# A change to a kernel

A Trainium2 kernel in raw Bass. Each change is traced through the code before it is run; then its result is given, and at the end why.

## The inputs

From the reference program:

~~~python
kernel_name = 'mk_hybrid_d2_jaxref_r8_5ebb2f'
~~~

The reference program's inputs, by name, type and shape:

~~~text
L0_attn_a_x: float32 [4, 512, 128]
L0_attn_a_w_qkv: float32 [128, 384]
L0_attn_a_b_qkv: float32 [384]
L0_attn_a_w_out: float32 [128, 128]
L0_attn_a_b_out: float32 [128]
L0_attn_a_w1_rpe: float32 [1, 32]
L0_attn_a_b1_rpe: float32 [32]
L0_attn_a_w2_rpe: float32 [32, 16]
L0_attn_a_b2_rpe: float32 [16]
L0_attn_b_Wq: float32 [128, 128]
L0_attn_b_Wk: float32 [128, 128]
L0_attn_b_Wv: float32 [128, 128]
L0_attn_b_Wo: float32 [128, 128]
L0_attn_b_bo: float32 [128]
L0_attn_b_gamma: float32 [128]
L0_attn_b_beta: float32 [128]
L0_ffn_gate_w: float32 [8, 128]
L0_ffn_w1: float32 [8, 128, 512]
L0_ffn_w2: float32 [8, 512, 128]
L1_attn_a_w_in: float32 [128, 512]
L1_attn_a_conv_w: float32 [256, 1, 4]
L1_attn_a_conv_b: float32 [256]
L1_attn_a_w_xproj: float32 [256, 32]
L1_attn_a_w_dt: float32 [256, 256]
L1_attn_a_b_dt: float32 [256]
L1_attn_a_A_log: float32 [256, 16]
L1_attn_a_D: float32 [256]
L1_attn_a_w_out: float32 [256, 128]
L1_attn_a_ln_g: float32 [128]
L1_attn_a_ln_b: float32 [128]
L1_attn_b_Wq: float32 [128, 128]
L1_attn_b_Wk: float32 [128, 128]
L1_attn_b_Wv: float32 [128, 128]
L1_attn_b_Wb: float32 [128, 4]
L1_attn_b_conv_q: float32 [128, 1, 4]
L1_attn_b_conv_k: float32 [128, 1, 4]
L1_attn_b_conv_v: float32 [128, 1, 4]
L1_attn_b_g: float32 [32]
L1_attn_b_Wo: float32 [128, 128]
L1_ffn_gate_weight: float32 [32, 128]
L1_ffn_gate_bias: float32 [32]
L1_ffn_w_gate: float32 [32, 128, 64]
L1_ffn_w_up: float32 [32, 128, 64]
L1_ffn_w_down: float32 [32, 64, 128]
L1_ffn_shared_w_gate: float32 [128, 64]
L1_ffn_shared_w_up: float32 [128, 64]
L1_ffn_shared_w_down: float32 [64, 128]
L1_ffn_anchor_w_gate: float32 [16, 128, 32]
L1_ffn_anchor_w_up: float32 [16, 128, 32]
L1_ffn_anchor_w_down: float32 [16, 32, 128]
~~~

## The kernel

This version passes the check below. Parts that the changes do not touch are left out, as marked.

~~~python
from contextlib import ExitStack
import concourse.bass as bass
from concourse import mybir
F32 = mybir.dt.float32
F32R = mybir.dt.float32r
BF16 = mybir.dt.bfloat16
I32 = mybir.dt.int32
ALU = mybir.AluOpType
ACT = mybir.ActivationFunctionType
AX_X = mybir.AxisListType.X
P = 128
B, T, D = 4, 512, 128
# ... lines 13 to 16 left out
class Core:
    def __init__(self, nc, ctx):
# ... lines 19 to 23 left out
        self.ident = self.sb("ident", [P, P])
        self.ident16 = self.sb("ident16", [P, P], BF16)
        self.eps = self.sb("eps", [P, 1])
        self.bank = [ctx.enter_context(nc.psum_tensor(f"bank{i}", [P, 512], F32)) for i in range(8)]
    def sb(self, name, shape, dt=F32, ctx=None):
        return (ctx or self.ctx).enter_context(self.nc.sbuf_tensor(name, shape, dt))
# ... lines 30 to 51 left out
def bcast(ap, *dims):
    return bass.AP(ap.tensor, ap.offset, [ap.ap[0], *dims])
class Norm:
# ... lines 55 to 66 left out
    def statistics(self, dve, link, src):
        for j in range(NT):
            last = dve.bn_stats(self.stats[:, j, :], src[:, j, :])
# ... lines 70 to 81 left out
    def normalise(self, dve, link):
# ... lines 83 to 85 left out
        for j in range(NT):
            dve.tensor_scalar(k.xn[:, j, :], k.x[:, j, :], self.mv[:, j, 0:1], self.rstd[:, j:j + 1],
                              ALU.subtract, ALU.mult).then_inc(self.xn_ready, 1)
    def tensor(self, pe, src=None, ready=None):
        k = self.k
        src = k.xn if src is None else src
        ready = self.xn_ready if ready is None else ready
        for g in range(B):
            pe.wait_ge(ready, 4 * (g + 1))
            for j in range(4):
                last = pe.transpose(k.bank[g][:, j * P:(j + 1) * P], src[:, 4 * g + j, :], k.ident[:])
            last.then_inc(self.turned, 1)
    def scalar_copy(self, act):
        k = self.k
        for g in range(B):
            act.wait_ge(self.turned, g + 1)
            act.activation(k.xnT[:, g * T:(g + 1) * T], k.bank[g][:], ACT.Copy).then_inc(self.xnT_ready, 1)
def layer_attention(k, tag, w_qkv, b_qkv, w_out, b_out, w1_rpe, b1_rpe, w2_rpe, b2_rpe):
    nc = k.nc
    HID, H = w2_rpe.shape
    HD = D // H
    PARTS = 8
    LIVE = 6 * HD
# ... lines 109 to 114 stand in the diff
    VW = 32
    STEPS = 8
    LAG = 11
    LAST = GROUPS * STEPS
    RING1, RING2, NPT, NSLOT = 3, 3, 8, 3
    PRODUCTS = [(0, 0), (0, 1), (1, 0), (1, 1), (0, 2), (2, 0)]
    with ExitStack() as ctx:
        def sb(name, shape, dt=F32):
            return k.sb(f"{tag}_{name}", shape, dt, ctx)
        def sem(name):
            return k.sem(f"{tag}_{name}")
        norm = Norm(k, tag, ctx)
        wqkv = sb("wqkv", [D, 3 * D])
        wout = sb("wout", [D, D])
        bqkv = sb("bqkv", [P, 3 * D])
        bout = sb("bout", [P, D])
        w1c = sb("w1c", [HID, 1])
        b1c = sb("b1c", [HID, 1])
# ... lines 133 to 149 stand in the diff
        part = sb("part", [P, 2, 3, NT, D], BF16)
        stack = sb("stack", [P, NSLOT, 2, TPB, GH, PARTS, HD], BF16)
        qkT = sb("qkT", [P, NSLOT, 2, 2, T], BF16)
        qmT = sb("qmT", [P, 2, 2, T], BF16)
        neg = sb("neg", [P, 2, T])
        nmax = sb("nmax", [P, 2, 2, TPB, 2])
        mrest = sb("mrest", [P, TPB, 2])
        probT = sb("probT", [P, NPT, T])
        rel = probT[0:HID, 0:2, :].rearrange("p a t -> p (a t)")
        mag = probT[0:HID, 2:4, :].rearrange("p a t -> p (a t)")
        curve = rel[0:H]
# ... lines 161 to 166 stand in the diff
        loaded_bias, loaded_parts = [sem("loaded_bias0"), sem("loaded_bias1")], [sem("loaded_parts0"), sem("loaded_parts1")]
        order, pool_order, act_order = sem("order"), sem("pool_order"), sem("act_order")
        rel_ready, curve_turned, curve_ready, curve_split, curve_stored = (
            sem("rel_ready"), sem("curve_turned"), sem("curve_ready"), sem("curve_split"), sem("curve_stored"))
        turn_ready, ident_ready, reversed_done, xnR_ready = sem("turn_ready"), sem("ident_ready"), sem("reversed"), sem("xnR_ready")
        side_ready, logd = sem("side_ready"), sem("logd")
        qkv_done, qkv_ready, parts_made = sem("qkv_done"), sem("qkv_ready"), sem("parts_made")
        stacked, v1_ready, turned, copied, m_ready = sem("stacked"), sem("v1_ready"), sem("parts_turned"), sem("copied"), sem("m_ready")
        scored, biased, scored_back, exped = sem("scored"), sem("biased"), sem("scored_back"), sem("exped")
        mixed, mixT_ready, mix_back, o_ready = sem("mixed"), sem("mixT_ready"), sem("mix_back"), sem("o_ready")
        o_turned, oT_ready, projected, added, x_ready = sem("o_turned"), sem("oT_ready"), sem("projected"), sem("added"), sem("x_ready")
        FIRST, END = -STEPS, (GROUPS - 1) * STEPS + 2 * LAG + 1
        turn_at = {}
        for step in range(FIRST, END):
            n, r = step // STEPS, step % STEPS
            what = {1: (n - 1, 1, True), 3: (n + 1, 0, False), 5: (n, 0, True), 7: (n + 1, 1, False)}.get(r)
            if what and 0 <= what[0] < GROUPS:
                turn_at[step] = what
        turn_place = {what: place for place, what in enumerate(turn_at.values())}
        def turns_before(step):
            return sum(at < step for at in turn_at)
        def group_at(step, lag):
            n, r = (step - lag) // STEPS, (step - lag) % STEPS
            return n if r == 0 and 0 <= n < GROUPS else None
        block = ctx.enter_context(nc.Block())
        @block.sync
        def _(sp):
            sp.dma_start(w1c[:], w1_rpe.rearrange("a h -> h a"), allow_slow_non_contiguous=True).then_inc(loaded_r, 16)
            sp.dma_start(b1c[:], b1_rpe.rearrange("(h a) -> h a", a=1)).then_inc(loaded_r, 16)
            sp.dma_start(w2[:], w2_rpe).then_inc(loaded_r, 16)
            sp.dma_start(b2c[:], b2_rpe.rearrange("(h a) -> h a", a=1)).then_inc(loaded_r, 16)
            sp.dma_start(wqkv[:], w_qkv).then_inc(loaded_w, 16)
            sp.dma_start(bqkv[:], b_qkv.partition_broadcast(P)).then_inc(loaded_w, 16)
            sp.dma_start(wout[:], w_out).then_inc(loaded_w, 16)
# ... lines 201 to 221 stand in the diff
            link = Link(pool, pool_order)
            pool.iota(rel, [[1, SPAN]], base=1 - T, channel_multiplier=0, allow_small_or_imprecise_dtypes=True).then_inc(rel_ready, 1)
            link(pool.memset(turn[:], 0.0))
            pool.affine_select(out=turn[:], in_=turn[:], compare_op=ALU.not_equal, fill=1.0, base=1 - P, pattern=[[1, P]], channel_multiplier=1)\
                .then_inc(turn_ready, 1)
            link(pool.memset(stack[:], 0.0))
            for slot in range(NSLOT):
                link(pool.memset(stack[:, slot, 1, :, :, PARTS - 2:PARTS, 0], 1.0))
            link(pool.memset(v1[:], 0.0))
            for slot in range(2):
                link(pool.memset(v1[:, slot, :, :, HD:HD + 1], 1.0))
            pool.wait_ge(loaded_w, 64)
            pool.wait_ge(norm.xn_ready, NT)
            pool.tensor_tensor(k.x[:], k.x[:], bcast(bout[:, 0:1], (0, NT), (1, D)), ALU.add).then_inc(x_ready, 1)
            def split(b):
                tiles = slice(b * TPB, (b + 1) * TPB)
                pool.wait_ge(qkv_ready, (b + 1) * TPB)
                for s in range(2):
                    whole, left = rest[:, 0, :, :], rest[:, 1, :, :]
                    link(pool.tensor_copy(whole, qk[:, tiles, s, :]))
                    for i in range(3):
                        last = pool.tensor_copy(part[:, s, i, tiles, :], whole if i == 0 else left)
                        link(last)
                        if i < 2:
                            link(pool.tensor_tensor(left, whole if i == 0 else left, part[:, s, i, tiles, :], ALU.subtract))
                pool.sem_inc(parts_made, 1)
            pool.wait_ge(parts_made, 2)
            for n in range(GROUPS + 1):
                if 0 < n < B:
                    split(n)
                if n < GROUPS:
                    g, b = n // B, n % B
                    tiles, columns = slice(b * TPB, (b + 1) * TPB), slice(g * GH * HD, (g + 1) * GH * HD)
                    if n >= NSLOT:
                        pool.wait_ge(turned, turn_place[n - NSLOT, 1, True] + 1)
                    for s in range(2):
                        for r, pair in enumerate(PRODUCTS):
                            last = pool.tensor_copy(stack[:, n % NSLOT, s, :, :, r, :], part[:, s, pair[s], tiles, columns].rearrange("p j (h d) -> p j h d", d=HD))
                    last.then_inc(stacked, 1)
                if n:
                    g, b = (n - 1) // B, (n - 1) % B
                    tiles, columns = slice(b * TPB, (b + 1) * TPB), slice(g * GH * HD, (g + 1) * GH * HD)
                    pool.wait_ge(qkv_ready, (b + 1) * TPB)
                    if n >= 3:
                        pool.wait_ge(mixed, (n - 2) * TPB)
                    pool.tensor_copy(v1[:, (n - 1) % 2, :, :, 0:HD], v[:, tiles, columns].rearrange("p j (h d) -> p j h d", d=HD)).then_inc(v1_ready, 1)
        @block.scalar
# ... lines 269 to 275 stand in the diff
            act.wait_ge(loaded_r, 64)
            link(act.activation(mag, mag, ACT.Relu, bias=b1c[:, 0:1], scale=w1c[:, 0:1]))
            norm.scalar_copy(act)
            for i in range(2):
# ... lines 280 to 286 stand in the diff
                bank = k.bank[7][:].bitcast(BF16)
                if maxima:
                    act.activation(qmT[:, n % 2, hp, :], bank[:, 0:T], ACT.Copy).then_inc(copied, 1)
                else:
                    act.activation(qkT[:, n % NSLOT, hp, :, :].rearrange("p s t -> p (s t)"), bank, ACT.Copy).then_inc(copied, 1)
            def exp(u):
                act.wait_ge(scored_back, u + 1)
                if u >= NPT:
                    act.wait_ge(mixed, (u - NPT) // GH + 1)
                act.activation(probT[:, u % NPT, :], k.bank[3 + u % RING2][:], ACT.Exp).then_inc(exped, 1)
            for step in range(FIRST, END):
                if step in turn_at:
                    copy_turn(step)
                if 0 <= step - LAG < LAST:
                    exp(2 * (step - LAG))
                    exp(2 * (step - LAG) + 1)
                n = group_at(step, 2 * LAG - 1)
                if n is not None:
                    act.wait_ge(mixed, (n + 1) * TPB)
                    if n >= 2:
                        act.wait_ge(mix_back, n - 1)
                    act.activation(mixT[:, n % 2, :], k.bank[6][:], ACT.Copy).then_inc(mixT_ready, 1)
            for g in range(B):
                act.wait_ge(o_turned, g + 1)
                act.activation(oT[:, g * T:(g + 1) * T], k.bank[g][:], ACT.Copy).then_inc(oT_ready, 1)
        @block.vector
        def _(dve):
# ... lines 314 to 317 left out
            link(dve.tensor_scalar(side, rel, 0.0, 2.0, ALU.is_ge, ALU.mult))
            link(dve.tensor_scalar(side, side, -1.0, None, ALU.add))
            dve.wait_ge(logd, 1)
            dve.tensor_tensor(mag, mag, side, ALU.mult).then_inc(side_ready, 1)
# ... lines 322 to 324 left out
                dve.tensor_copy(xnR[:, g * T:(g + 1) * T], k.bank[4 + g][:]).then_inc(xnR_ready, 1)
            def split_first_batch():
                dve.wait_ge(qkv_ready, TPB)
                for s in range(2):
                    left = rest[:, s, :, :]
                    for i in range(3):
                        src = qk[:, 0:TPB, s, :] if i == 0 else left
                        last = dve.tensor_copy(part[:, s, i, 0:TPB, :], src)
                        if i < 2:
                            link(last)
                            link(dve.tensor_tensor(left, src, part[:, s, i, 0:TPB, :], ALU.subtract))
                    last.then_inc(parts_made, 1)
            dve.wait_ge(loaded_w, 64)
            dve.wait_ge(norm.turned, B)
            for t in range(NT):
                dve.wait_ge(qkv_done, t + 1)
                ps = k.bank[4 + t % 4]
                dve.tensor_tensor(v[:, t, :], ps[:, 2 * D:3 * D], bqkv[:, 2 * D:3 * D], ALU.add)
                if t == 0:
                    link(dve.tensor_scalar(bqkv[:, 0:D], bqkv[:, 0:D], SCALE, None, ALU.mult))
                dve.scalar_tensor_tensor(qk[:, t, 0, :], ps[:, 0:D], SCALE, bqkv[:, 0:D], ALU.mult, ALU.add)
# ... lines 346 to 352 stand in the diff
                n, r, e = u // (2 * STEPS), u // 2 % STEPS, u % 2
                hp, j = r // TPB, r % TPB
                dve.wait_ge(scored, u + 1)
                if u >= 2:
                    dve.wait_ge(biased, u - 1)
                first = bcast(bias[:, n // B % 2, 2 * hp + e, T - P + j * P:T - P + j * P + 1], (-P, TPB), (1, P))
                dve.tensor_tensor_reduce(out=neg[:, u % 2, :].rearrange("p (c i) -> p c i", i=P), in0=k.bank[u % RING1][:].rearrange("p (c i) -> p c i", i=P),
                                         in1=first, scale=-1.0, scalar=3e38, op0=ALU.add, op1=ALU.min,
                                         accum_out=nmax[:, n % 2, hp, j, e:e + 1]).then_inc(biased, 1)
            def lay_maxima(n, hp):
                dve.wait_ge(biased, (2 * n + hp + 1) * STEPS)
                if n or hp:
                    dve.wait_ge(m_ready, 2 * n + hp)
                src, slots = nmax[:, n % 2, hp, :, :], stack[:, n % NSLOT, 0, :, 2 * hp:2 * hp + 2, :, 0]
                link(dve.tensor_copy(slots[:, :, :, PARTS - 2], src))
                link(dve.tensor_tensor(mrest[:], src, slots[:, :, :, PARTS - 2], ALU.subtract))
                dve.tensor_copy(slots[:, :, :, PARTS - 1], mrest[:]).then_inc(m_ready, 1)
            for step in range(END):
                n, r = step // STEPS, step % STEPS
                if step < LAST:
                    if r == 0 and n % B == 0:
                        dve.wait_ge(loaded_bias[n // B % 2], 16 * (n // B // 2 + 1))
# ... lines 375 to 381 left out
                if n is not None:
# ... lines 383 to 386 left out
                    ov = k.bank[7][:].rearrange("p (j h d) -> p j h d", h=GH, d=VW)
                    link(dve.reciprocal(rsum[:], ov[:, :, :, HD]))
                    dst = o[:, b * TPB:(b + 1) * TPB, g * GH * HD:(g + 1) * GH * HD].rearrange("p j (h d) -> p j h d", d=HD)
                    dve.tensor_tensor(dst, ov[:, :, :, 0:HD], rsum[:].unsqueeze(3).to_broadcast([P, TPB, GH, HD]), ALU.mult).then_inc(o_ready, 1)
# ... lines 391 to 393 left out
                xb = k.x[:, g * TPB:(g + 1) * TPB, :].rearrange("p j d -> p (j d)")
                dve.tensor_tensor(xb, xb, k.bank[4 + g][:], ALU.add).then_inc(added, 1)
        @block.tensor
        def _(pe):
            pe.wait_ge(act_order, 1)
            for i in range(2):
                pe.matmul(k.bank[4 + i][0:H, :], w2[:], mag[:, i * T:(i + 1) * T], start=True, stop=True).then_inc(curve_turned, 1)
            norm.tensor(pe)
            pe.wait_ge(curve_ready, 2)
            pe.wait_ge(turn_ready, 1)
            for g in range(B):
                for j in range(TPB):
                    last = pe.matmul(k.bank[4 + g][:, j * P:(j + 1) * P], k.xn[:, g * TPB + j, :], turn[:], start=True, stop=True)
                last.then_inc(reversed_done, 1)
            pe.wait_ge(loaded_w, 64)
            for t in range(NT):
                pe.wait_ge(norm.xnT_ready, t // TPB + 1)
                pe.wait_ge(xnR_ready, max(t // TPB, min(t, 3)) + 1)
                if t >= 4:
                    pe.wait_ge(qkv_ready, t - 3)
# ... lines 414 to 420 stand in the diff
                if maxima:
                    pe.wait_ge(m_ready, 2 * n + hp + 1)
                else:
                    pe.wait_ge(stacked, n + 1)
                if place:
                    pe.wait_ge(copied, place)
                backs = sum(group_at(at, 2 * LAG) is not None for at in range(step))
                if backs:
                    pe.wait_ge(o_ready, backs)
                bank = k.bank[7][:].bitcast(BF16)
                for s in range(1 if maxima else 2):
                    for j in range(TPB):
                        last = pe.transpose(bank[:, s * T + j * P:s * T + (j + 1) * P],
                                            stack[:, n % NSLOT, s, j, 2 * hp:2 * hp + 2, :, :].rearrange("p h r d -> p (h r d)"), k.ident16[:])
                last.then_inc(turned, 1)
            def score(step):
                n, r = step // STEPS, step % STEPS
                hp, j = r // TPB, r % TPB
                if j == 0:
                    pe.wait_ge(copied, turn_place[n, hp, False] + 1)
                for e in range(2):
                    u, rows = 2 * step + e, slice(64 * e, 64 * e + LIVE)
                    if u >= RING1:
                        pe.wait_ge(biased, u - RING1 + 1)
                    pe.matmul(k.bank[u % RING1][:], qkT[rows, n % NSLOT, hp, 0, j * P:(j + 1) * P], qkT[rows, n % NSLOT, hp, 1, :],
                              start=True, stop=True).then_inc(scored, 1)
            def score_back(at):
                n, r = at // STEPS, at % STEPS
                c, hp = r // 2, r % 2
# ... lines 450 to 466 stand in the diff
                    pe.wait_ge(v1_ready, n + 1)
                    if n:
                        pe.wait_ge(mixT_ready, n)
                for h in range(GH):
                    last = pe.matmul(k.bank[6][VW * h:VW * (h + 1), :], v1[:, n % 2, c, h, :], probT[:, (n * 2 * STEPS + GH * c + h) % NPT, :],
                                     start=(c == 0), stop=(c == TPB - 1), tile_position=(0, VW * h))
                last.then_inc(mixed, 1)
            for step in range(FIRST, END):
                if 0 <= step < LAST:
                    score(step)
                if step in turn_at:
                    turn_parts(step)
                if 0 <= step - LAG < LAST:
                    score_back(step - LAG)
                for c in range(TPB):
                    n = group_at(step, LAG + 3 + 2 * c)
                    if n is not None:
                        mix(n, c)
                n = group_at(step, 2 * LAG)
                if n is not None:
                    pe.wait_ge(mixT_ready, n + 1)
# ... lines 488 to 490 left out
                    for j in range(TPB):
                        last = pe.transpose(k.bank[7][:, j * P:(j + 1) * P], mixT[:, n % 2, j * P:(j + 1) * P], k.ident[:])
                    last.then_inc(mix_back, 1)
            pe.wait_ge(o_ready, GROUPS)
            for g in range(B):
                for j in range(TPB):
                    last = pe.transpose(k.bank[g][:, j * P:(j + 1) * P], o[:, g * TPB + j, :], k.ident[:])
# ... lines 498 to 503 left out
def layer_moe_experts(k, tag, gate_w, w1, w2):
# ... lines 505 to 509 left out
    R = B * E
    assert CAP == P and CAP % 8 == 0 and E % 2 == 0 and FT == B
    with ExitStack() as ctx:
        def sb(name, shape, dt=F32):
            return k.sb(f"{tag}_{name}", shape, dt, ctx)
# ... lines 515 to 526 left out
        rows = sb("rows", [R, 2, T])
# ... lines 528 to 557 left out
        def _(sp):
            sp.dma_start(gw[:], gate_w).then_inc(loaded_gw, 16)
            sp.sem_inc(w_used, 2)
            with sp.Fori(0, E // 2) as i:
                for s in range(2):
                    sp.wait_ge(w_used, i * 2 + s + 1)
                    sp.dma_start(w1s[:, s, :], w1[bass.ds(i * 2 + s, 1), :, :].rearrange("e d f -> d (e f)")).then_inc(loaded_w[s], 16)
                    sp.dma_start(w2s[:, s, :, :], w2[bass.ds(i * 2 + s, 1), :, :].rearrange("e (t p) d -> p (e t) d", p=P))\
                        .then_inc(loaded_w[s], 16)
        @block.gpsimd
        def _(pool):
# ... lines 569 to 573 left out
            for i in range(2):
                pool.wait_ge(part_made, i + 1)
                pool.tensor_tensor(left[:], k.xn[:] if i == 0 else left[:], xpart[:, i, :, :], ALU.subtract).then_inc(part_taken, 1)
            pool.wait_ge(slots_ready, 1)
            with pool.Fori(0, E // 2) as i:
                for s in range(2):
                    pool.wait_ge(pick_used, i * 2 + s + 1)
                    pool.tensor_copy(own[:, s, :], slots[:, bass.ds(i * 2 + s, 1), :].rearrange("p e j -> p (e j)")).then_inc(own_ready, 1)
# ... lines 582 to 588 left out
        def _(act):
# ... lines 590 to 592 left out
            act.activation(xpart[:, 0, :, :], k.xn[:], ACT.Copy).then_inc(part_made, 1)
            act.wait_ge(shifted, 1)
            act.activation(probs[:], probs[:], ACT.Exp).then_inc(exped, 1)
            for i in range(2):
                act.wait_ge(part_taken, i + 1)
                act.activation(xpart[:, i + 1, :, :], left[:], ACT.Copy).then_inc(part_made, 1)
            act.activation(table[:], k.eps[:], ACT.Gelu)
            with act.Fori(0, E // 2) as i:
                for s in range(2):
# ... lines 602 to 604 left out
                    act.activation(xin[:], k.bank[0][:], ACT.Copy).then_inc(xin_copied, 1)
# ... lines 606 to 611 left out
        def _(dve):
# ... lines 613 to 625 left out
            dve.tensor_tensor(probs[:], logits, bcast(lmax[:, 0:1], (1, NT), (0, E)), ALU.subtract).then_inc(shifted, 1)
# ... lines 627 to 633 left out
            link(dve.tensor_copy(rows[:, 0, :], k.bank[6][0:R, :]))
            for r in range(CAP // 8):
                link(dve.max(best[:], rows[:, r % 2, :]))
                link(dve.match_replace(rows[:, 1 - r % 2, :], best[:], rows[:, r % 2, :], -1.0))
            link(dve.tensor_scalar(chosen[:], rows[:, (CAP // 8) % 2, :], 0.0, None, ALU.is_lt))
# ... lines 639 to 645 left out
            with dve.Fori(0, E // 2) as i:
                for s in range(2):
                    e = i * 2 + s
                    dve.tensor_copy(gate[:], gates[:, bass.ds(e, 1), :].rearrange("p e j -> p (e j)")).then_inc(gate_ready, 1)
# ... lines 650 to 664 left out
        def _(pe):
            norm.tensor(pe)
            pe.wait_ge(loaded_gw, 16)
            pe.transpose(k.bank[4][:, 0:E], gw[:], k.ident[0:E, 0:E]).then_inc(gwT_turned, 1)
# ... lines 669 to 677 left out
            for j in range(TPB):
                last = pe.transpose(k.bank[6][0:R, j * P:(j + 1) * P], probs[:, j * B:(j + 1) * B, :].rearrange("p n e -> p (n e)"), k.ident[:])
            last.then_inc(rows_turned, 1)
            pe.wait_ge(slot_ready, 1)
            for j in range(TPB):
                last = pe.transpose(k.bank[7][:, j * R:(j + 1) * R], slot[:, j * P:(j + 1) * P], k.ident[0:R, 0:R])
# ... lines 684 to 694 left out
            def turn(e, s, n):
# ... lines 696 to 698 left out
                for j in range(TPB):
                    last = pe.transpose(k.bank[3 + n % 2][:].bitcast(BF16)[:, j * P:(j + 1) * P], pick[:, s, n * TPB + j, :], k.ident16[:])
# ... lines 701 to 743 left out
def layer_linear_attention(k, tag, Wq, Wk, Wv, Wo, bo, gamma, beta):
    nc = k.nc
    with ExitStack() as ctx:
        def sb(name, shape, dt=F32):
            return k.sb(f"{tag}_{name}", shape, dt, ctx)
# ... lines 749 to 782 left out
        def _(sp):
            for dst, src in ((wqv[:, 0:D], Wq), (wqv[:, D:2 * D], Wv), (wk[:], Wk), (wo[:], Wo)):
                sp.dma_start(dst, src).then_inc(loaded_w, 16)
            for dst, src in ((bov, bo), (gam, gamma), (bet, beta)):
                sp.dma_start(dst[:], src.partition_broadcast(P)).then_inc(loaded_w, 16)
# ... lines 788 to 795 left out
        def _(act):
            norm.scalar_sqrt(act)
            norm.scalar_copy(act)
            for t in range(NT):
                act.wait_ge(qmax_ready, t + 1)
                act.wait_ge(v_ready, t + 1)
                act.activation(qe[:, t, :], k.bank[4 + t % 2][:, 0:D], ACT.Exp, bias=nqmax[:, t:t + 1], accum_out=qsum[:, t:t + 1]).then_inc(qe_ready, 1)
            for b in range(B):
                act.wait_ge(kmax_ready, b + 1)
                act.activation(keT[:, b, :], k.bank[6 + b % 2][:], ACT.Exp, bias=nkmax[:, b:b + 1], accum_out=ksum[:, b:b + 1]).then_inc(ke_ready, 1)
            for b in range(B):
                act.wait_ge(q_turned, b + 1)
                act.activation(qeT[:, b, :], k.bank[2 + b % 2][:], ACT.Copy).then_inc(qT_copied, 1)
            norm2.scalar_sqrt(act)
        @block.vector
        def _(dve):
# ... lines 812 to 845 left out
            for t in range(NT):
                last = dve.tensor_scalar(r[:, t, :], r[:, t, :], norm2.mv[:, t, 0:1], norm2.rstd[:, t:t + 1], ALU.subtract, ALU.mult)
# ... lines 848 to 851 left out
        def _(pe):
# ... lines 853 to 864 left out
            for b in range(B):
# ... lines 866 to 868 left out
                for j in range(TPB):
                    last = pe.transpose(k.bank[2 + b % 2][:, j * P:(j + 1) * P], qe[:, b * TPB + j, :], k.ident[:])
                last.then_inc(q_turned, 1)
            for b in range(B):
# ... lines 873 to 875 left out
                for j in range(TPB):
                    last = pe.transpose(k.bank[b % 2][:, j * P:(j + 1) * P], keT[:, b, j * P:(j + 1) * P], k.ident[:])
# ... lines 878 to 896 left out
def layer_scan(k, tag, w_in, conv_w, conv_b, w_xproj, w_dt, b_dt, A_log, Dskip, w_out, ln_g, ln_b):
    nc = k.nc
    DI, N = A_log.shape
# ... lines 900 to 904 left out
    with ExitStack() as ctx:
        def sb(name, shape, dt=F32):
            return k.sb(f"{tag}_{name}", shape, dt, ctx)
# ... lines 908 to 930 left out
        spread = sb("spread", [3 * 2 * N, 2 * N, P], BF16)
# ... lines 932 to 960 left out
        def _(pool):
# ... lines 962 to 964 left out
            link(pool.memset(spread[:], 0.0))
            for part in range(3):
                link(pool.affine_select(out=spread[:], in_=spread[:], compare_op=ALU.not_equal, fill=1.0, base=-2 * N * part,
# ... lines 968 to 979 left out
        def _(act):
# ... lines 981 to 984 left out
            for g in range(B):
                act.wait_ge(norm2.turned, g + 1)
                act.activation(k.xnT[:, g * T:(g + 1) * T], k.bank[g][:], ACT.Identity, bias=lngb[:, 1:2], scale=lngb[:, 0:1])\
# ... lines 988 to 993 left out
            for b in range(B):
                for m in range(2 * C):
# ... lines 996 to 998 left out
                    if m < C:
                        act.activation(xp[:, m, b, TAPS - 1:], bank[:], ACT.Copy).then_inc(xz_copied, 1)
# ... lines 1001 to 1005 left out
            for b in range(B):
                for c in range(C):
                    i = b * C + c
                    act.wait_ge(dt_done, i + 1)
                    link(act.activation(dtx[:, c, b, :], k.bank[i % 4][:], ACT.Abs, bias=cols[:, 1, c:c + 1]))
                    act.activation(dtx[:, c, b, :], dtx[:, c, b, :], ACT.Exp, scale=-1.0).then_inc(dt_ready, 1)
            act.wait_ge(dt_ready, C * B)
            for c in range(C):
                act.activation(dtx[:, c, :, :], dtx[:, c, :, :], ACT.Ln, bias=1.0).then_inc(soft_ready, 1)
            link(act.activation(A[:].rearrange("p c n -> p (c n)"), A[:].rearrange("p c n -> p (c n)"), ACT.Exp))
            link(act.activation(A[:].rearrange("p c n -> p (c n)"), A[:].rearrange("p c n -> p (c n)"), ACT.Copy, scale=-1.0))
            act.wait_ge(dtx_ready, C)
            for g in range(B // G2):
                with act.Fori(0, N) as n:
                    for i in range(UN):
                        q = g * Q + n * UN + i
                        bb, c = i // C, i % C
                        if c == 0:
                            act.wait_ge(b_done, g * QB + n * G2 + bb + 1)
                            act.wait_ge(push_ready, q + C)
                            act.activation(bsb[:, bb, :], k.bank[4 + bb][:], ACT.Copy).then_inc(b_copied, 1)
                        act.wait_ge(scanned, q + 1)
                        act.sem_inc(waited, 1)
                        act.activation(keep[:, i, :], dt_[:, c, g * G2 + bb, :], ACT.Exp, scale=A[:, c, bass.ds(n, 1)]).then_inc(keep_ready, 1)
        @block.vector
        def _(dve):
# ... lines 1032 to 1039 left out
            for t in range(NT):
                dve.tensor_scalar(z2[:, t, :], k.xn[:, t, :], norm2.mv[:, t, 0:1], norm2.rstd[:, t:t + 1],
                                  ALU.subtract, ALU.mult).then_inc(z2_ready, 1)
# ... lines 1043 to 1053 left out
            for b in range(B):
# ... lines 1055 to 1060 left out
                link(dve.tensor_tensor(r1[:], ps, t1[:], ALU.subtract))
                link(dve.tensor_copy(t2[:], r1[:]))
                link(dve.tensor_tensor(r2[:], r1[:], t2[:], ALU.subtract))
# ... lines 1064 to 1108 left out
        def _(pe):
# ... lines 1110 to 1134 left out
            for g in range(B // G2):
                pe.wait_ge(gated, C * B + g * UN)
                def spread_b(n, bb):
                    pe.wait_ge(b_copied, g * QB + n * G2 + bb + 1)
                    sel = spread[:, bass.ds(n, 1), :].rearrange("r n p -> r (n p)")
                    pe.matmul(k.bank[4 + bb][:], sel, bc[:, g * G2 + bb, :], start=True, stop=True).then_inc(b_done, 1)
                def spread_c(n, bb):
                    pe.wait_ge(hc_ready, g * Q + n * UN + (bb + 1) * C)
                    sel = spread[:, bass.ds(n + N, 1), :].rearrange("r n p -> r (n p)")
                    pe.matmul(k.bank[6 + bb][:], sel, bc[:, g * G2 + bb, :], start=True, stop=True).then_inc(c_done, 1)
                def accumulate(n, i):
                    pe.wait_ge(hc_ready, g * Q + n * UN + i + 1 + UN)
                    pe.matmul(k.bank[i][:], k.ident[:], hc[:, i, :], start=False, stop=False, skip_group_check=True).then_inc(summed, 1)
# ... lines 1148 to 1151 left out
                for i in range(UN):
                    pe.matmul(k.bank[i][:], k.ident[:], xc[:, i % C, g * G2 + i // C, :], start=True, stop=False, skip_group_check=True)
# ... lines 1154 to 1169 left out
def layer_moe_tokens(k, tag, gate_weight, gate_bias, w_gate, w_up, w_down, s_gate, s_up, s_down, a_gate, a_up, a_down):
    nc = k.nc
    E, I = w_gate.shape[0], w_gate.shape[2]
# ... lines 1173 to 1176 left out
    ET, AT = E * I // P, L * AI // P
# ... lines 1178 to 1183 left out
    with ExitStack() as ctx:
        def sb(name, shape, dt=F32):
            return k.sb(f"{tag}_{name}", shape, dt, ctx)
# ... lines 1187 to 1226 left out
        spread = sb("spread", [P, (ET + AT) * P], BF16)
# ... lines 1228 to 1257 left out
        def _(pool):
# ... lines 1259 to 1263 left out
            link(pool.memset(spread[:], 0.0))
            for part in range(3):
                v = spread[:, 0:ET * P].rearrange("r (e i) -> r e i", i=I)
                link(pool.affine_select(out=v, in_=v, compare_op=ALU.not_equal, fill=1.0, base=-E * part,
                                        pattern=[[-1, E], [0, I]], channel_multiplier=1))
            v = spread[:, ET * P:].rearrange("r (e i) -> r e i", i=AI)
# ... lines 1270 to 1273 left out
            for n, (t0, t1) in enumerate(((LATE, TILES), (0, LATE // 2), (LATE // 2, LATE))):
                piece = slice(t0 * P, t1 * P)
# ... lines 1276 to 1281 left out
                for raw, high, low in ((wu, wu_high, wu_low), (wg, wg_high, wg_low)):
                    last = pool.tensor_tensor(low[:, piece], raw[:, piece], high[:, piece].bitcast(F32), ALU.subtract)
                last.then_inc(low_ready, 1)
        @block.scalar
        def _(act):
            norm.scalar_sqrt(act)
            for g in range(B):
                act.wait_ge(norm.turned, g + 1)
                act.activation(k.xnT[:, g * T:(g + 1) * T], k.bank[g][:], ACT.Copy).then_inc(norm.xnT_ready, 1)
                act.activation(x_high[:, g * T:(g + 1) * T], k.bank[g][:], ACT.Copy).then_inc(x_high_ready, 1)
            act.wait_ge(logits_ready, 1)
            act.activation(score[:].rearrange("p j e -> p (j e)"), k.bank[5][:], ACT.Sigmoid).then_inc(score_ready, 1)
            for n in range(EARLY * B):
# ... lines 1295 to 1297 left out
                act.activation(up_e[:, i, c * T:(c + 1) * T], k.bank[2 + n % 2][:], ACT.Copy).then_inc(early_kept, 1)
            for g in range(2):
                act.wait_ge(stack_turned, g + 1)
                act.activation(stackT[:, g * 1024:(g + 1) * 1024], k.bank[6 + g][0:STK, :].bitcast(BF16), ACT.Copy)\
# ... lines 1302 to 1308 left out
        def _(dve):
# ... lines 1310 to 1316 left out
            for g in range(B):
                dve.wait_ge(x_high_ready, g + 1)
                xg = slice(g * T, (g + 1) * T)
                dve.tensor_tensor(x_low[:, xg], k.xnT[:, xg], x_high[:, xg].bitcast(F32), ALU.subtract).then_inc(x_low_ready, 1)
# ... lines 1321 to 1373 left out
            link(dve.tensor_tensor(rest[:], cw[:], stack[:, :, 0:E], ALU.subtract))
            link(dve.tensor_copy(stack[:, :, E:2 * E], rest[:]))
            link(dve.tensor_tensor(rest[:], rest[:], stack[:, :, E:2 * E], ALU.subtract))
            dve.tensor_copy(stack[:, :, 2 * E:3 * E], rest[:]).then_inc(stack_ready, 1)
            dve.wait_ge(early_kept, EARLY * B)
            with dve.Fori(0, B) as c:
                link.start(c, TILES - 1)
                for t in range(TILES):
# ... lines 1382 to 1385 left out
                    else:
                        sl, up = silu_e[:, t - LATE, bass.ds(c * T, T)], up_e[:, t - LATE, bass.ds(c * T, T)]
# ... lines 1388 to 1396 left out
                xc = k.x[:].rearrange("p j d -> p (j d)")[:, bass.ds(c * T, T)]
# ... lines 1398 to 1400 left out
        def _(pe):
            def gate_up(bank, high, low, t, c):
                w, x = slice(t * P, (t + 1) * P), bass.ds(c * T, T)
# ... lines 1404 to 1408 left out
            pe.transpose(k.bank[4][:, 0:E], gw[:], k.ident[0:E, 0:E]).then_inc(gwT_turned, 1)
# ... lines 1410 to 1423 left out
            for j in range(NT):
                g, o = 6 + j // 8, j % 8
                last = pe.transpose(k.bank[g][0:STK, :].bitcast(BF16)[:, o * P:(o + 1) * P], stack[:, j, :], k.ident16[:])
# ... lines 1427 to 1432 left out
            with pe.Fori(0, B) as c:
                wc = stackT[:, bass.ds(c * T, T)]
                def products(t):
# ... lines 1436 to 1442 left out
                    spread_t = pe.matmul(k.bank[4 + t % 2][:], spread[0:STK, t * P:(t + 1) * P], wc, start=True, stop=True)
# ... lines 1444 to 1447 left out
                def down(t):
# ... lines 1449 to 1451 left out
                    for j in range(TPB):
                        last = pe.matmul(k.bank[6][:, j * D:(j + 1) * D], hidden[:, t % 2, j * P:(j + 1) * P],
                                         wd[:, t, :], start=(t == 0 and j == 0), stop=(t == TILES - 1), skip_group_check=True)
# ... lines 1455 to 1460 left out
def layer_delta(k, tag, Wq, Wk, Wv, Wb, conv_q, conv_k, conv_v, g, Wo):
    nc = k.nc
    H = Wb.shape[1]
    HD = D // H
# ... lines 1465 to 1468 left out
    with ExitStack() as ctx:
        def sb(name, shape, dt=F32):
            return k.sb(f"{tag}_{name}", shape, dt, ctx)
# ... lines 1472 to 1475 left out
        wb = sb("wb", [D, H])
        wbr = sb("wbr", [D, H, HD])
# ... lines 1478 to 1522 left out
        NW = 5 + 3 + H
# ... lines 1524 to 1527 left out
        def _(sp):
# ... lines 1529 to 1534 left out
            for h in range(H):
                sp.dma_start(gc[h * HD:(h + 1) * HD, :], g.rearrange("(d a) -> d a", a=1)).then_inc(loaded_w, 16)
        @block.gpsimd
        def _(pool):
# ... lines 1539 to 1542 left out
            hcol = of_head[:].rearrange("p (a h) -> p a h", h=H)
            link(pool.memset(of_head[:], 1.0))
            link(pool.affine_select(out=hcol, in_=hcol, compare_op=ALU.is_ge, fill=0.0, base=0, pattern=[[0, HD // H], [-HD, H]], channel_multiplier=1))
            link(pool.affine_select(out=hcol, in_=hcol, compare_op=ALU.is_ge, fill=0.0, base=HD - 1, pattern=[[0, HD // H], [HD, H]], channel_multiplier=-1))
            link(pool.memset(to_head[:], 0.0))
            for b in range(B):
                tv = to_head[:].rearrange("p (h d) -> p h d", d=HD)
                link(pool.affine_select(out=tv, in_=tv, compare_op=ALU.not_equal, fill=1.0, base=-HD * b, pattern=[[-1, H], [0, HD]], channel_multiplier=1))
# ... lines 1551 to 1561 left out
            link(pool.tensor_scalar(ident2[:], k.ident[:], 2.0, None, ALU.mult))
# ... lines 1563 to 1572 left out
        def _(act):
# ... lines 1574 to 1583 left out
            for b in range(B):
                for i in range(3):
                    n = b * 3 + i
                    act.wait_ge(in_done, n + 1)
                    act.activation(xp[:, i, b, TAPS - 1:], k.bank[4 + n % 4][:], ACT.Copy).then_inc(in_copied, 1)
# ... lines 1589 to 1597 left out
            for n in range(2 * B):
                act.wait_ge(n_turned, n + 1)
                dst = (kbn, vbn)[n // B]
                act.activation(dst[:, (n % B) * TPB:(n % B + 1) * TPB, :].rearrange("p j d -> p (j d)"), k.bank[n % 2][:], ACT.Copy).then_inc(n_ready, 1)
            for l in range(1, LEVELS):
                for b in range(B):
# ... lines 1604 to 1606 left out
                    act.activation(xx[:, b, :], k.bank[b % 2][:], ACT.Copy).then_inc(x_ready, 1)
            for b in range(B):
                act.wait_ge(wu_done, b + 1)
                act.activation(wT[:, b, :], k.bank[b % 2][:], ACT.Copy).then_inc(w_copied, 1)
# ... lines 1611 to 1614 left out
            act.activation(root[:, 0, :], k.bank[0][:], ACT.Sqrt, scale=1.0 / HD, bias=k.eps[:, 0:1]).then_inc(oroot_ready, 1)
        @block.vector
        def _(dve):
# ... lines 1618 to 1620 left out
            dve.tensor_copy(wbr[:], bcast(wb[:, 0:1], (1, H), (0, HD))).then_inc(wbr_ready, 1)
# ... lines 1622 to 1647 left out
            idb = bcast(k.ident[:, 0:1], (0, TPB), (1, P))
            for b in range(B):
                dve.wait_ge(x_done, b + 1)
                dve.wait_ge(cT_ready, b + 1)
                dve.tensor_tensor(m[:, b, :].rearrange("p (j i) -> p j i", i=P), idb, k.bank[b % 2][:].rearrange("p (j i) -> p j i", i=P), ALU.subtract)\
                    .then_inc(m_ready, 1)
                dve.tensor_tensor(mT[:, b, :].rearrange("p (j i) -> p j i", i=P), idb, cT[:, b, :].rearrange("p (j i) -> p j i", i=P), ALU.subtract)\
                    .then_inc(mT_ready, 1)
            for l in range(1, LEVELS):
                for b in range(B):
# ... lines 1658 to 1661 left out
                    dve.tensor_tensor(m[:, b, :], m[:, b, :], k.bank[4 + b % 2][:], ALU.subtract).then_inc(m_ready, 1)
                    dve.tensor_tensor(mT[:, b, :], mT[:, b, :], k.bank[6 + b % 2][:], ALU.subtract).then_inc(mT_ready, 1)
            dve.wait_ge(mT_ready, LEVELS * B)
            id2 = bcast(ident2[:, 0:1], (0, TPB), (1, P))
            for b in range(B):
                mv = mT[:, b, :].rearrange("p (j i) -> p j i", i=P)
                dve.scalar_tensor_tensor(mv, mv, 3.0, id2, ALU.mult, ALU.subtract).then_inc(t_ready, 1)
# ... lines 1669 to 1673 left out
            for src, dst in ((wT, ka), (uT, kbv)):
                for b in range(B):
                    link(dve.tensor_tensor(prod[:], s3[:, 1, b, :], src[:, b, :], ALU.mult))
# ... lines 1677 to 1688 left out
            link(dve.tensor_tensor(u0[:], first(uT[:]), u0[:], ALU.subtract))
# ... lines 1690 to 1707 left out
        def _(pe):
# ... lines 1709 to 1723 left out
            def lengths(bank, squares, done):
                for b in range(B):
                    last = pe.matmul(bank[HD * b:HD * (b + 1), :], of_head[:], squares[:, b, :], start=True, stop=True, tile_position=(0, HD * b))
                last.then_inc(done, 1)
            def spread_inverse(i, b, bank):
                r = slice(HD * b, HD * b + H)
                pe.matmul(bank[:], to_head[r, :], root[r, i, :], start=True, stop=True, tile_position=(HD * b, 0)).then_inc(inv_spread, 1)
# ... lines 1731 to 1738 left out
            for n in range(2 * B):
# ... lines 1740 to 1743 left out
                for j in range(TPB):
                    src = (kb[:, b, j * P:(j + 1) * P], s3[:, 2, b, j * P:(j + 1) * P])[i]
                    last = pe.transpose(k.bank[n % 2][:, j * P:(j + 1) * P], src, k.ident[:])
                last.then_inc(n_turned, 1)
            pe.wait_ge(unit_ready, 2 * B)
            for b in range(B):
                if b >= 2:
                    pe.wait_ge(aT_ready, b - 1)
                for j in range(TPB):
                    c = slice(j * P, (j + 1) * P)
# ... lines 1754 to 1757 left out
            for b in range(B):
# ... lines 1759 to 1761 left out
                for j in range(TPB):
                    c = slice(j * P, (j + 1) * P)
                    last = pe.transpose(k.bank[b % 2][:, c], cT[:, b, c], k.ident[:])
                last.then_inc(x_done, 1)
            for l in range(1, LEVELS):
                def cross(b):
# ... lines 1768 to 1771 left out
                    for j in range(TPB):
                        c = slice(j * P, (j + 1) * P)
                        last = pe.matmul(k.bank[b % 2][:, c], cT[:, b, c], m[:, b, c], start=True, stop=True)
                    last.then_inc(x_done, 1)
                def close(b):
# ... lines 1777 to 1781 left out
                    for j in range(TPB):
                        c = slice(j * P, (j + 1) * P)
                        pe.matmul(k.bank[4 + b % 2][:, c], mT[:, b, c], xx[:, b, c], start=True, stop=True)
                    for j in range(TPB):
                        c = slice(j * P, (j + 1) * P)
# ... lines 1787 to 1794 left out
            for b in range(B):
# ... lines 1796 to 1799 left out
                for src, bank in ((kbn, k.bank[b % 2]), (vbn, k.bank[2 + b % 2])):
                    for j in range(TPB):
                        c = slice(j * P, (j + 1) * P)
                        last = pe.matmul(bank[:, c], src[:, b * TPB + j, :], mT[:, b, c], start=True, stop=True)
# ... lines 1804 to 1812 left out
            for b in range(B):
                pe.wait_ge(on_ready, b + 1)
                for j in range(TPB):
                    c = slice(j * P, (j + 1) * P)
                    last = pe.matmul(k.bank[b][:, c], o[:, b, c], wo[:], start=True, stop=True)
                last.then_inc(out_done, 1)
def build(nc, a, out):
    with ExitStack() as ctx:
        k = Core(nc, ctx)
        x_loaded, made = k.sem("x_loaded"), k.sem("made")
        with nc.Block() as block:
# ... lines 1824 to 1828 left out
            def _(pool):
                link = Link(pool, made)
                link(pool.memset(k.eps[:], LN_EPS))
                pool.memset(k.ident16[:], 0.0)
                link(pool.memset(k.ident[:], 0.0))
                for m in (k.ident, k.ident16):
# ... lines 1835 to 1867 left out
def kernel(**inputs):
# ... lines 1869 to 1874 left out
    for name in _INS:
        arr = _np.ascontiguousarray(inputs[name])
        arrays[f"in_{name}_dram"] = arr
        args[name] = nc.dram_tensor(f"in_{name}_dram", arr.shape, _mybir.dt.from_np(arr.dtype), kind="ExternalInput").ap()
    out = nc.dram_tensor("out_0_dram", (4, 512, 128), _mybir.dt.float32, kind="ExternalOutput").ap()
# ... lines 1880 to 1882 left out
~~~

## The check

Each version is built for the chip and then run in the instruction-level simulator with its race detector on. The run must end, and the outputs must be finite and agree with the reference within bounds. A version can fail by a data race, a semaphore race, a deadlock, NaN or inf, wrong values, a read of memory that it has not written, or a refusal by the build. The simulator fills memory that was never written with NaN and refuses most reads of bytes that still belong to an earlier tile.

## Change 1, to the kernel above

~~~diff
--- before.py
+++ after.py
@@ -109,6 +109,8 @@
     SCALE = float(HD) ** -0.5
     SPAN = 2 * T
     WIDE = 2 * T - P
+    CG = 32
+    LONG = 2 * T - CG
     GH = 4
     NG = H // GH
     GROUPS = NG * B
@@ -133,17 +135,14 @@
         w2 = sb("w2", [HID, H])
         b2c = sb("b2c", [H, 1])
         turn = sb("turn", [P, P])
-        ident_r = sb("ident_r", [P, P], F32R)
+        spread = sb("spread", [3 * CG, CG], BF16)
         scratch = nc.dram_tensor(f"{tag}_scratch", [H, SPAN], F32)
-        scratch_high = nc.dram_tensor(f"{tag}_scratch_high", [H, SPAN], F32)
-        scratch_low = nc.dram_tensor(f"{tag}_scratch_low", [H, SPAN], F32)
+        scratch_parts = nc.dram_tensor(f"{tag}_scratch_parts", [3, H, SPAN], BF16)
         table = sb("table", [P, 2, NT * 2 * D])
         bias = table[:, :, 0:GH * WIDE].rearrange("p s (h w) -> p s h w", w=WIDE)
         qk = table[:, 1, :].rearrange("p (t s d) -> p t s d", s=2, d=D)
-        bias_high = sb("bias_high", [P, 2, GH, WIDE], F32R)
-        bias_low = sb("bias_low", [P, 2, GH, WIDE], F32R)
-        curve_high = bias_high[0:H, 1, :, :].rearrange("p h w -> p (h w)")[:, 0:SPAN]
-        curve_low = bias_low[0:H, 1, :, :].rearrange("p h w -> p (h w)")[:, 0:SPAN]
+        bias_parts = sb("bias_parts", [3 * CG, 2, GH, LONG], BF16)
+        curve_parts = bias_parts[0:H, 1, :, :].rearrange("p h w -> p (h w)")[:, 0:3 * SPAN].rearrange("p (i s) -> p i s", s=SPAN)
         v = k.xn
         v1 = sb("v1", [P, 2, TPB, GH, VW])
         rest = sb("rest", [P, 2, TPB, D])
@@ -161,6 +160,7 @@
         xnR = probT[:, 4:8, :].rearrange("p a t -> p (a t)")
         mixT = sb("mixT", [P, 2, T])
         side = mixT[0:HID, :, :].rearrange("p a t -> p (a t)")
+        curve_left = side[0:H]
         rsum = sb("rsum", [P, TPB, GH])
         o, oT = k.xn, k.xnT
         loaded_w, loaded_r = sem("loaded_w"), sem("loaded_r")
@@ -201,21 +201,21 @@
             sp.dma_start(bout[:], b_out.partition_broadcast(P)).then_inc(loaded_w, 16)
             sp.wait_ge(curve_ready, 2)
             sp.dma_start(scratch[:, :], curve).then_inc(curve_stored, 16)
-            sp.wait_ge(curve_split, 2)
-            sp.dma_start(scratch_high[:, :], curve_high.bitcast(F32)).then_inc(curve_stored, 16)
-            sp.dma_start(scratch_low[:, :], curve_low.bitcast(F32)).then_inc(curve_stored, 16)
-            sp.wait_ge(curve_stored, 48)
+            sp.wait_ge(curve_split, 4)
+            sp.dma_start(scratch_parts.rearrange("i h s -> h i s"), curve_parts).then_inc(curve_stored, 16)
+            sp.wait_ge(curve_stored, 32)
             for g in range(NG):
                 if g == 1:
                     sp.wait_ge(parts_made, 2 + B - 1)
                 if g >= 2:
                     sp.wait_ge(biased, (g - 1) * B * 2 * STEPS)
-                src = [bass.AP(d, g * GH * SPAN, [[1, P], [SPAN, GH], [1, WIDE]]) for d in (scratch, scratch_high, scratch_low)]
-                sp.dma_start(bias[:, g % 2, :, :], src[0]).then_inc(loaded_bias[g % 2], 16)
+                whole = bass.AP(scratch, g * GH * SPAN, [[1, P], [SPAN, GH], [1, WIDE]])
+                sp.dma_start(bias[:, g % 2, :, :], whole).then_inc(loaded_bias[g % 2], 16)
                 if g >= 2:
                     sp.wait_ge(scored_back, (g - 1) * B * 2 * STEPS)
-                sp.dma_start(bias_high[:, g % 2, :, :].bitcast(F32), src[1]).then_inc(loaded_parts[g % 2], 16)
-                sp.dma_start(bias_low[:, g % 2, :, :].bitcast(F32), src[2]).then_inc(loaded_parts[g % 2], 16)
+                for i in range(3):
+                    part_i = bass.AP(scratch_parts, (i * H + g * GH) * SPAN, [[1, CG], [SPAN, GH], [1, LONG]])
+                    sp.dma_start(bias_parts[i * CG:(i + 1) * CG, g % 2, :, :], part_i).then_inc(loaded_parts[g % 2], 16)
         @block.gpsimd
         def _(pool):
             k.clear_past()
@@ -269,7 +269,9 @@
         def _(act):
             link = Link(act, act_order)
             norm.scalar_sqrt(act)
-            act.activation(ident_r[:], k.ident[:], ACT.Copy).then_inc(ident_ready, 1)
+            for i in range(3):
+                at = slice(i * CG, (i + 1) * CG)
+                act.activation(spread[at, :], k.ident16[at, at], ACT.Copy).then_inc(ident_ready, 1)
             act.wait_ge(side_ready, 1)
             act.activation(mag, mag, ACT.Ln, bias=1.0).then_inc(logd, 1)
             act.wait_ge(side_ready, 2)
@@ -280,7 +282,9 @@
                 act.wait_ge(curve_turned, i + 1)
                 act.activation(curve[:, i * T:(i + 1) * T], k.bank[4 + i][0:H, :], ACT.Identity, bias=b2c[:, 0:1]).then_inc(curve_ready, 1)
             act.wait_ge(curve_ready, 2)
-            act.activation(curve_high, curve, ACT.Copy).then_inc(curve_split, 1)
+            act.activation(curve_parts[:, 0, :], curve, ACT.Copy).then_inc(curve_split, 1)
+            act.wait_ge(curve_split, 2)
+            act.activation(curve_parts[:, 1, :], curve_left, ACT.Copy).then_inc(curve_split, 1)
             def copy_turn(step):
                 n, hp, maxima = turn_at[step]
                 act.wait_ge(turned, turn_place[turn_at[step]] + 1)
@@ -346,7 +350,10 @@
                 dve.tensor_tensor(qk[:, t, 1, :], ps[:, D:2 * D], bqkv[:, D:2 * D], ALU.add).then_inc(qkv_ready, 1)
                 if t == 0:
                     dve.wait_ge(curve_split, 1)
-                    dve.tensor_tensor(curve_low, curve, curve_high.bitcast(F32), ALU.subtract).then_inc(curve_split, 1)
+                    dve.tensor_tensor(curve_left, curve, curve_parts[:, 0, :], ALU.subtract).then_inc(curve_split, 1)
+                if t == 2:
+                    dve.wait_ge(curve_split, 3)
+                    dve.tensor_tensor(curve_parts[:, 2, :], curve_left, curve_parts[:, 1, :], ALU.subtract).then_inc(curve_split, 1)
                 if t == TPB - 1:
                     split_first_batch()
             def reduce_max(u):
@@ -414,7 +421,7 @@
                 pe.matmul(k.bank[4 + t % 4][:, 0:D], k.xnT[:, t * P:(t + 1) * P], wqkv[:, 0:D], start=True, stop=True)
                 pe.matmul(k.bank[4 + t % 4][:, D:3 * D], xnR[:, t * P:(t + 1) * P], wqkv[:, D:3 * D], start=True, stop=True).then_inc(qkv_done, 1)
             pe.wait_ge(qkv_ready, NT)
-            pe.wait_ge(ident_ready, 1)
+            pe.wait_ge(ident_ready, 3)
             def turn_parts(step):
                 n, hp, maxima = turn_at[step]
                 place = turn_place[turn_at[step]]
@@ -450,17 +457,19 @@
                 if r < 2:
                     pe.wait_ge(copied, turn_place[n, hp, True] + 1)
                 if r == 0 and n % B == 0:
-                    pe.wait_ge(loaded_parts[n // B % 2], 32 * (n // B // 2 + 1))
+                    pe.wait_ge(loaded_parts[n // B % 2], 48 * (n // B // 2 + 1))
                 for e in range(2):
                     u, rows = 2 * at + e, slice(64 * e, 64 * (e + 1))
                     if u >= RING2:
                         pe.wait_ge(exped, u - RING2 + 1)
-                    pe.matmul(k.bank[3 + u % RING2][:], qkT[rows, n % NSLOT, hp, 1, c * P:(c + 1) * P], qmT[rows, n % 2, hp, :], start=True, stop=False)
+                    pe.matmul(k.bank[3 + u % RING2][:], qkT[rows, n % NSLOT, hp, 1, c * P:(c + 1) * P], qmT[rows, n % 2, hp, :], start=True, stop=True)
                 for e in range(2):
                     u, w0 = 2 * at + e, T - P - c * P
-                    pe.matmul(k.bank[3 + u % RING2][:], ident_r[:], bias_high[:, n // B % 2, 2 * hp + e, w0:w0 + T], start=False, stop=False)
-                    pe.matmul(k.bank[3 + u % RING2][:], ident_r[:], bias_low[:, n // B % 2, 2 * hp + e, w0:w0 + T], start=False, stop=True)\
-                        .then_inc(scored_back, 1)
+                    for i in range(P // CG):
+                        w = w0 + i * CG
+                        last = pe.matmul(k.bank[3 + u % RING2][i * CG:(i + 1) * CG, :], spread[:], bias_parts[:, n // B % 2, 2 * hp + e, w:w + T],
+                                         start=False, stop=True, skip_group_check=True, tile_position=(0, i * CG))
+                    last.then_inc(scored_back, 1)
             def mix(n, c):
                 pe.wait_ge(exped, n * 2 * STEPS + GH * (c + 1))
                 if c == 0:
~~~

### Trace

1. Hunks in order.
 - Constants CG=32 and LONG=2T−32=992 are added.
 - `ident_r`, `scratch_high/low` and `bias_high/low` go. `spread` [96,32] BF16, `scratch_parts` [3,H,1024] BF16 in DRAM and `bias_parts` [96,2,4,992] BF16 come. `curve_parts` is a view of slot 1.
 - `curve_left` is a view of `mixT` through `side`.
 - sync: one store of `curve_parts`, waits `curve_split` 4 and `curve_stored` 32, and three loads per g on `loaded_parts`.
 - scalar: three copies build `spread` (`ident_ready` reaches 3); two `curve_parts` writes.
 - vector: the residual at t==0 and the third part at t==2.
 - tensor: waits `ident_ready` 3 and `loaded_parts` 48; eight column-tiled matmuls per step add the bias in banks 3 to 5.

2. Shapes. `PARTS`=8 and 64 rows per head give HD=8, H=16, NG=4, GROUPS=16. `bias_parts` costs 2·4·992·2 = 15872 bytes per partition, where the removed pair cost 57344. SBUF use falls. Slot 1 holds 4·992 = 3968 elements and `curve_parts` takes 3·1024 = 3072, so the view fits in partitions 0 to 15.

3. Are the `spread` writes legal and is their source made? `act.activation(spread[at, :], k.ident16[at, at], ACT.Copy)` starts at partitions 0, 32 and 64 on both sides, SBUF to SBUF. `ident16` is made in `build` by `pool.memset(k.ident16[:], 0.0)` with `for m in (k.ident, k.ident16)`, in the earlier block that also makes `ident`. Each diagonal block is a 32×32 identity, so spread[32i+a, b] is 1 where a=b. All 96 rows are written. The increments come from one engine and the wait is for all 3.

4. Does the split chain order every read? ACT waits `curve_ready` 2, writes part 0 and increments to 1. DVE at t==0 waits 1, writes `curve_left = curve − part0` and increments to 2. ACT waits 2, writes part 1, increments to 3. DVE at t==2 waits 3, writes part 2, increments to 4. Sync waits 4. Each threshold can be reached only by its one increment, since each producer waits on the previous one. The DVE read of its own `curve_left` at t==2 is covered too: 3 implies 2, which fires on the completion of the t==0 write. This matters because the Trainium skill's VectorE page says DRAIN alone does not make a same-engine read-after-write safe.

5. Could ACT's new wait for 2 deadlock? At that point ACT has issued `norm.scalar_copy` and both `curve` activations. DVE at t==0 needs `qkv_done` 1; PE needs `curve_ready` 2, `turn_ready`, `xnT_ready` and `xnR_ready`, the last written by DVE before its t loop. None needs a later ACT instruction. For t==2, PE's `qkv_done` 3 uses bank 6 and needs no `qkv_ready` wait because t<4. DVE then waits for ACT's part 1, which needs only the t==0 write. The chain has no cycle.

6. Who else holds the `curve_left` bytes? `side` is last read by `dve.tensor_tensor(mag, mag, side, ALU.mult).then_inc(side_ready, 1)`. ACT's Relu on `mag` comes after `act.wait_ge(side_ready, 2)`, then PE's curve matmuls, `curve_ready` and `curve_split` 1 follow, so the overwrite is ordered. The next owner is `mixT`, first written by ACT at step 21 after `mixed` 4. That needs `exped`, then `scored_back`, then `loaded_parts` 48, then `curve_split` 4. The t==2 read has finished.

7. Does any load overwrite a live `curve_parts`? Only g=1 targets slot 1 first, after `sp.wait_ge(curve_stored, 32)`. Exactly two stores of 16 feed that semaphore, so 32 means both landed, both the SBUF reads and the DRAM writes. The store's SBUF side is [16,3,1024]; the DRAM view `i h s -> h i s` has that shape, a contiguous last dim and matching dtype. `scratch_parts.rearrange` is called on the tensor handle rather than on a slice; the class's code is not printed, and the language's own example writes `tensor.rearrange`. This stays a small build risk.

8. Load bounds: `[[1, CG], [SPAN, GH], [1, LONG]]` reaches 31+991 = 1022 within a 1024 row. The last start is (2·16+12)·1024 and the fourth head ends below 48·1024. Destination partitions are 0–31, 32–63 and 64–95, so every byte that PE reads is loaded. `curve` itself has all 1024 columns.

9. Load counts: g=0 gives `loaded_parts[0]` 48 and g=1 gives `loaded_parts[1]` 48; PE waits 48·1 at n=0 and n=4. For g=2, sync first waits `scored_back` 64, which follows all use of slot 0 and PE's first wait of 48; then n=8 waits 96. g=3 waits 128 and n=12 waits 96. No mixing of increments between rounds.

10. Index arithmetic of the new matmul. Output partition 32i+m, column t receives the sum of three parts of curve[m + w0 + 32i + t], and the old form gave curve[p + w0 + t] with p=32i+m. These agree. At c=0, w0=384 and i=3: w=480, end 992 = LONG. At c=3, w0=0, i=0: 0 to 512. In range.

11. Does accumulation survive `stop=True` and four partial writes? The q·k matmul has `start=True` over all 128 partitions and 512 columns, so per the Trainium skill's PSUM page the bits are set in all four quadrants of that bank, and `last_mm` has no effect. Each following `start=False` matmul covers exactly one quadrant and adds. `skip_group_check=True` covers the group test on those. Banks 3, 4, 5 rotate by u%3, guarded by `exped` before the start matmul.

12. Can the lone increment on i=3 fire before i=0..2 finish? The column tiles may overlap, but the TensorE page of the Trainium skill says MATMULs start and complete in program order and that a single increment on the last tile is sound. ACT's whole-bank Exp therefore waits for all four.

13. Is a row-tile collision possible? The skill warns of different row tiles writing one bank. The q·k matmul for e=0 uses rows 0–63 and the bias one rows 0–95 in the same bank. Their row groups overlap, so they share array rows. For e=1, rows 64–127 overlap rows 64–95. `tile_position=(0, i*CG)` matches SBUF start 0 and PSUM start 32i. K=96 at row 0 takes the full row span. Both operands are BF16, N=512, one bank.

14. Dtypes on DVE: `curve_left` FP32 minus BF16 into BF16, all starting at partition 0, all SBUF, no accumulator. Three BF16 parts carry about 24 bits, so the bias is at least as close as before; the maxima still use FP32 `bias`.

15. Weighing: no fault followed. The riskiest access is the quadrant-wise accumulation into banks 3–5, closed by the full-bank `start=True` matmul and in-order completion. Residual doubt lies with builder checks on the 96-row column tile and the handle's `rearrange`. The forecast is a pass.

Verdict before the run: it passes the check (chance of passing: 83 in 100).

### Result

The version passed the check. It also gave the right result on a Trainium2 chip.

## Why change 1 passed

A near version failed with a data race:

~~~text
PsumBankConflict: PSUM bank conflict (core 0): PE WRITE(bank4) and the earlier Activation READ(bank4) both use PSUM bank 4, partitions 0-31, and nothing orders them: the earlier instruction is Activation instruction #23 and engine PE is only synchronized with Activation instructions through #22.
Prior Instruction I-520 : ACT Activation wait:S[la_scored_back]>=2 out=[dt.float32@la_probT_set+512:[[4096, 128], [1, 512]]] in=[dt.float32@bank4_set:[[512, 128], [1, 512]], 0, 1, 0] func=ActivationFunctionType.Exp  update:S[la_exped]++1
[cut]
~~~

From that version to this one:

~~~diff
--- before.py
+++ after.py
@@ -467,6 +467,6 @@
                     u, w0 = 2 * at + e, T - P - c * P
                     for i in range(P // CG):
-                        at = w0 + i * CG
-                        last = pe.matmul(k.bank[3 + u % RING2][i * CG:(i + 1) * CG, :], spread[:], bias_parts[:, n // B % 2, 2 * hp + e, at:at + T],
+                        w = w0 + i * CG
+                        last = pe.matmul(k.bank[3 + u % RING2][i * CG:(i + 1) * CG, :], spread[:], bias_parts[:, n // B % 2, 2 * hp + e, w:w + T],
                                          start=False, stop=True, skip_group_check=True, tile_position=(0, i * CG))
                     last.then_inc(scored_back, 1)
~~~

The easiest place to break is the bias loop in `score_back(at)`. For each `e` it recomputes `u, w0 = 2 * at + e, T - P - c * P`, so `at` must survive the inner loop. `w = w0 + i * CG` leaves it alone.

The near version wrote `at = w0 + i * CG`. At `at`=1, `c` is 0 and `w0` is 384. After `e`=0 `at` is 480, so `e`=1 takes `u`=961, and 961 % 3 = 1 selects bank 4 instead of bank 3 for `u`=3. At `at`=0 the wrong 961 still lands in bank 4, where `u`=1 belongs, so the slip stays hidden there.

I-520 waits for `la_scored_back` at 2, reads bank 4 and writes at offset 512: it is `exp(1)`. For `u`=3, PE had waited only for `exped` 1, which is `exp(0)`. That fits "only synchronized with Activation instructions through #22". The exact PE write is likely this first `e`=1 matmul, since the message does not number it.

With `w`, each bias matmul goes to the bank whose `start=True` matmul and, from `u`=3 on, `exped` wait came earlier in the same call. The rule on one bank and quadrant comes from the message and the Trainium skill's PSUM page.

The trace in hindsight. The forecast was right. 

Step 11 decided it: banks 3 to 5 go by `u % RING2` behind the `exped` wait, and the bits are set across the bank. It took for granted that `u` is the same in both loops; no step asked whether the inner loop alters `at`, the near version's fault.

Step 7's doubt about `scratch_parts.rearrange` and step 15's about the 96-row tile are settled: the build accepted both. The chip run also gave right values. Two remarks were guesses: step 13's "K=96 at row 0 takes the full row span" and step 14's "at least as close as before". Step 3 rested partly on left-out lines for filling `ident16`.

To carry over. When a nested loop is added inside a function whose parameter is used again on the outer loop's next trip, check that no new local takes the parameter's name, and recompute the bank index for the second trip of more than one call.
